# A change to a kernel

A Trainium2 kernel in raw Bass. Each change is traced through the code before it is run; then its result is given, and at the end why.

## The inputs

From the reference program:

~~~python
kernel_name = 'mk_decoder_postln_d1_seqx_r8_f72ed7'
~~~

The reference program's inputs, by name, type and shape:

~~~text
x: float32 [16, 64, 128]
ctx_1024: float32 [16, 64, 128]
L0_attn_W1: float32 [128, 384]
L0_attn_b1: float32 [384]
L0_attn_W2: float32 [128, 128]
L0_attn_b2: float32 [128]
L0_xattn_wq: float32 [128, 128]
L0_xattn_bq: float32 [128]
L0_xattn_wk: float32 [128, 128]
L0_xattn_bk: float32 [128]
L0_xattn_wv: float32 [128, 128]
L0_xattn_bv: float32 [128]
L0_xattn_wo: float32 [128, 128]
L0_xattn_bo: float32 [128]
L0_ffn_norm1_w: float32 [128]
L0_ffn_Wq: float32 [128, 128]
L0_ffn_Wk: float32 [128, 32]
L0_ffn_Wv: float32 [128, 32]
L0_ffn_Wo: float32 [128, 128]
L0_ffn_norm2_w: float32 [128]
L0_ffn_router_w: float32 [128, 8]
L0_ffn_router_b: float32 [8]
L0_ffn_W1: float32 [8, 128, 512]
L0_ffn_b1: float32 [8, 512]
L0_ffn_W2: float32 [8, 128, 512]
L0_ffn_b2: float32 [8, 512]
L0_ffn_W3: float32 [8, 512, 128]
L0_ffn_b3: float32 [8, 128]
~~~

## The kernel

This version passes the check below. Parts that the changes do not touch are left out, as marked.

~~~python
from contextlib import ExitStack
import numpy as np
import concourse.bass as bass
from concourse import mybir
F32 = mybir.dt.float32
BF16 = mybir.dt.bfloat16
I32 = mybir.dt.int32
ALU = mybir.AluOpType
ACT = mybir.ActivationFunctionType
AX = mybir.AxisListType
P = 128
D = 128
S = 64
B = 16
NT = B * S // P
HD = 8
NP = 8
FF = 512
NE = 8
SCALE = float(HD) ** -0.5
STAGES = 3
STEPS = STAGES * NT
RT_EXP = 12
LN_EPS = 1e-5
RMS_EPS = 1e-6
NG = 26
NJ = 24
C_ID = 0
C_I2 = C_ID + P
C_MASK = C_I2 + S
C_COS = C_MASK + 512
C_SIN = C_COS + D
C_MA = C_SIN + D
C_M8 = C_MA + 2
C_IOTA = C_M8 + NP
C_TRI = C_IOTA + P
C_J = C_TRI + P
C_K = C_J + NG
C_LT = C_K + NE
C_P = C_LT + NE * NE
C_T = C_P + 1
C_ORD = C_T + 2 * NT
C_END = C_ORD + NE
def decoder_kernel(nc, t_in, consts, out):
    ctx = ExitStack()
    with ctx:
        def sb(name, shape, dt=F32):
            return ctx.enter_context(nc.sbuf_tensor(name, shape, dt))
        def sem(name):
            return ctx.enter_context(nc.semaphore(name))
        bank = [ctx.enter_context(nc.psum_tensor(f"bank{i}", [P, 512], F32)) for i in range(8)]
        ps_score = [bank[0], bank[1]]
        ps_pt = [bank[2], bank[3]]
        ps_xt, ps_qkv, ps_o, ps_y = bank[4], bank[5], bank[6], bank[7]
        ps_v = ps_xt[:, 2 * P:3 * P]
        cst = sb("cst", [P, C_END])
        ident = cst[:, C_ID:C_ID + P]
        fold2 = cst[:, C_I2:C_I2 + S]
        mask_a = cst[:, C_MA:C_MA + 2]
        mask_p = cst[:, C_M8:C_M8 + NP]
        ident_bf = sb("ident_bf", [P, P], BF16)
        mask_bf = sb("mask_bf", [P, 512], BF16)
# ... lines 63 to 71 left out
        wx_raw = sb("wx_raw", [P, 4, D])
        wkv_raw = sb("wkv_raw", [P, 2, 32])
        w_q = sb("w_q", [P, 3, D])
        w_k = sb("w_k", [P, 3, D])
        w_v = sb("w_v", [P, 3, D])
        w_o = sb("w_o", [P, 3, D])
        bias_col = sb("bias_col", [P, 3, 3])
        bias_qa = sb("bias_qa", [P, 3, 2])
        bias_row = sb("bias_row", [P, 2, D])
        w_norm = sb("w_norm", [P, 2, D])
        rope_c = sb("rope_c", [P, D])
        rope_s = sb("rope_s", [P, D])
        xt = sb("xt", [P, 2, 2, P])
        q2 = sb("q2", [P, 3, 2, 2, S])
        kt = sb("kt", [P, 2, P])
        k2 = sb("k2", [P, 3, 2, NP, S])
        vbd = sb("vbd", [P, 4, 2, 4, 2, 17])
        s_sb = sb("s_sb", [P, 2, 512])
        p_sb = sb("p_sb", [P, 2, 512])
        pt_sb = sb("pt_sb", [P, 2, 512])
        smax = sb("smax", [P, 2, NP])
        rsum = sb("rsum", [P, 2, 2 * NP])
        o_sb = sb("o_sb", [P, 2, 2, NP, 2, HD])
        ot_sb = sb("ot_sb", [P, 2, P])
        res = sb("res", [P, 2, D])
        stats = sb("stats", [P, 2, 6])
        mv = sb("mv", [P, 2, 2])
        rstd = sb("rstd", [P, 2, 4])
        half_neg = sb("half_neg", [P, 1])
        all_in = sb("all_in", [P, 1])
        rope_a = sb("rope_a", [P, D])
        rope_b = sb("rope_b", [P, D])
        sq = sb("sq", [P, D])
        w1 = sb("w1", [P, NE, FF])
        w2 = sb("w2", [P, NE, FF])
        w3 = sb("w3", [P, NE, 4, D])
        rw = sb("rw", [P, NE])
        rb = sb("rb", [P, NE])
        b_raw = sb("b_raw", [NE, 2 * FF + D])
        b_hi = sb("b_hi", [NE, 2 * FF + D], BF16)
        b_mid = sb("b_mid", [NE, 2 * FF + D], BF16)
        b_lo = sb("b_lo", [NE, 2 * FF + D], BF16)
        b_row = sb("b_row", [3, NE, 2 * FF + D], BF16)
        xm = sb("xm", [P, NT, D])
        xmt = sb("xmt", [P, NT, D])
        logit = sb("logit", [P, NT, NE])
        rt = sb("rt", [P, 8, NT, NE])
        rv = sb("rv", [P, 8, NT])
        sel = sb("sel", [P, NT, NE], BF16)
        tri_bf = sb("tri_bf", [P, P], BF16)
        iota_bf = sb("iota_bf", [P, P], BF16)
        all1_bf = sb("all1_bf", [P, P], BF16)
        over = sb("over", [P, NE, NE])
        n_tiles = sb("n_tiles", [P, NE])
        first = sb("first", [P, NE])
        ex_f = sb("ex_f", [1, NJ, NE])
# ... lines 128 to 130 left out
        last_i = sb("last_i", [1, 2], I32)
        dest = sb("dest", [P, NT, NE])
        slot_f = sb("slot_f", [P, 2, NT])
        slot_i = sb("slot_i", [P, 2, NT], I32)
        part_i = sb("part_i", [P, 2, 2 * NT], I32)
        part_f = sb("part_f", [P, 2, 2 * NT])
        lo_hot = sb("lo_hot", [P, 2 * NT, P], BF16)
        hi_hot = sb("hi_hot", [P, 2 * NT, NG])
        hi_p = sb("hi_p", [P, 2 * NT, NG], BF16)
        hi_t = sb("hi_t", [P, 2 * NT, NG], BF16)
        tok_i = sb("tok_i", [P, NG], I32)
        xs = sb("xs", [P, 2, P])
        xgt = sb("xgt", [P, 2, P])
# ... lines 144 to 168 left out
        c_bqa = sem("c_bqa")
        c_rope = sem("c_rope")
        c_resb = sem("c_resb")
        c_bparts = sem("c_bparts")
        c_half = sem("c_half")
        c_hot = sem("c_hot")
        pe_wx = sem("pe_wx")
# ... lines 176 to 212 left out
        d_rt = sem("d_rt")
        a_rt = sem("a_rt")
        pe_rank = sem("pe_rank")
        pe_tok = sem("pe_tok")
        d_sel = sem("d_sel")
        d_ex = sem("d_ex")
        d_xs = sem("d_xs")
        d_hot = sem("d_hot")
        d_tok = sem("d_tok")
        xm_out = sem("xm_out")
        y_zero = sem("y_zero")
        y_out_s = sem("y_out_s")
        g_all = sem("g_all")
        g_gather = sem("g_gather")
# ... lines 227 to 238 left out
        xm_d = nc.dram_tensor("xm_scratch", (NT * P, D), F32, kind="Internal").ap()
        y_d = nc.dram_tensor("y_scratch", (NJ * P, D), F32, kind="Internal").ap()
        block = ctx.enter_context(nc.Block())
        def rstd_sum(n):
            return mv[:, n % 2, 0:1]
        def cnt_rs(n):
            return n + 1 if n < NT else (NT + 2 * (n - NT + 1) if n < 2 * NT else 3 * NT + (n - 2 * NT + 1))
        @block.sync
        def _(sp):
# ... lines 248 to 250 left out
            sp.dma_start(w_o[:, 0, :], t_in["L0_attn_W2"]).then_inc(in_w, 16)
            b1 = t_in["L0_attn_b1"].rearrange("(h c d) -> c h d", c=3, d=HD)
            for c in range(3):
                sp.dma_start(bias_col[:, 0, c:c + 1], b1[c].rearrange("h (d u) -> h d u", u=1)).then_inc(in_b, 16)
            for c, n in enumerate(("bq", "bk", "bv")):
                sp.dma_start(bias_col[:, 1, c:c + 1],
                             t_in["L0_xattn_" + n].rearrange("(d u) -> d u", u=1)).then_inc(in_b, 16)
# ... lines 258 to 264 left out
            sp.dma_start(rb[:, :], t_in["L0_ffn_router_b"].rearrange("(a e) -> a e", a=1)
                         .to_broadcast([P, NE])).then_inc(in_moe, 16)
            sp.wait_ge(c_bparts, 5)
            for k, part in enumerate((b_hi, b_mid, b_lo)):
                sp.dma_start(b_row[k:k + 1, :, :], part[:, :]).then_inc(in_brow, 16)
            sp.wait_ge(c_zero, 7)
            sp.dma_start(y_d.rearrange("(a q) e -> q a e", q=P), eo[:, :, :]).then_inc(y_zero, 16)
# ... lines 272 to 274 left out
            sp.wait_ge(y_zero, 16)
            sp.wait_ge(d_ex, 1)
            last = sp.value_load(last_i[0:1, 0:1], min_val=NT - 1, max_val=NJ // 2 - 1)
            with sp.Fori(0, last + 1) as i:
                sp.wait_ge(d_eo, 2 * i + 2)
                sp.dma_start(y_d.rearrange("(a q) e -> q a e", q=P)[:, bass.ds(i * 2, 2), :],
                             eo[:, bass.ds(i * 2, 2), :]).then_inc(y_out_s, 16)
            for t in range(NT):
                sp.wait_ge(d_fin, t + 1)
                sp.dma_start(out.rearrange(tiles, c=2)[:, t, :], y_out[:, t, :]).then_inc(out_done, 16)
            sp.wait_ge(out_done, 16 * NT)
        MOE_LOADS = 16 * (2 + NE + 2)
        @block.gpsimd
        def _(pool):
            g = nc.gpsimd
            g.memset(half_neg[:, :], -0.5).then_inc(c_half, 1)
            pool.wait_ge(in_cst, 16)
            pool.wait_ge(in_w, 32)
            wv = w_raw[:, :].rearrange("e (h c d) -> e c h d", c=3, d=HD)
            for c, w in enumerate((w_q, w_k, w_v)):
                g.tensor_copy(w[:, 0, :].rearrange("e (h d) -> e h d", d=HD), wv[:, c]).then_inc(c_wq, 1)
            pool.wait_ge(in_b, 96)
            pool.wait_ge(c_zero, 6)
            for s in range(3):
                for a in range(2):
                    g.tensor_tensor(bias_qa[:, s, a:a + 1], bias_col[:, s, 0:1], mask_a[:, a:a + 1],
                                    ALU.mult).then_inc(c_bqa, 1)
            def first_residual():
                pool.wait_ge(in_x, 16)
                pool.wait_ge(in_w3rd, 16 * 11)
                g.tensor_tensor(res_b[:, 0, :, :], x_tok[:, :, :],
                                bias_row[:, 0:1, :].to_broadcast([P, NT, D]), ALU.add).then_inc(c_resb, 1)
            def late_setup():
                g.tensor_tensor(rope_c[:, :], cst[:, C_COS:C_COS + D], w_norm[:, 0, :], ALU.mult).then_inc(c_rope, 1)
                g.tensor_tensor(rope_s[:, :], cst[:, C_SIN:C_SIN + D], w_norm[:, 0, :], ALU.mult).then_inc(c_rope, 1)
                for i, w in enumerate((w_k, w_v)):
                    g.tensor_copy(w[:, 2, :].rearrange("e (g r d) -> e g r d", r=4, d=HD),
                                  wkv_raw[:, i, :].rearrange("e (g u d) -> e g u d", u=1, d=HD)
                                  .to_broadcast([P, 4, 4, HD])).then_inc(c_wq, 1)
                g.tensor_copy(b_hi[:, :], b_raw[:, :]).then_inc(c_bparts, 1)
                pool.wait_ge(c_bparts, 1)
                g.tensor_tensor(b_raw[:, :], b_raw[:, :], b_hi[:, :], ALU.subtract).then_inc(c_bparts, 1)
                pool.wait_ge(c_bparts, 2)
                g.tensor_copy(b_mid[:, :], b_raw[:, :]).then_inc(c_bparts, 1)
                pool.wait_ge(c_bparts, 3)
                g.tensor_tensor(b_raw[:, :], b_raw[:, :], b_mid[:, :], ALU.subtract).then_inc(c_bparts, 1)
                pool.wait_ge(c_bparts, 4)
                g.tensor_copy(b_lo[:, :], b_raw[:, :]).then_inc(c_bparts, 1)
            def expand_keys(n):
                pool.wait_ge(a_k, n + 1)
                if n >= 3:
                    pool.wait_ge(pe_s, 2 * (n - 2))
                g.tensor_tensor(
                    k2[:, n % 3, :, :, :],
                    kt[:, n % 2, :].rearrange("c (b u k) -> c b u k", b=2, u=1).to_broadcast([P, 2, NP, S]),
                    mask_p.rearrange("c (v p u) -> c v p u", v=1, u=1).to_broadcast([P, 2, NP, S]),
                    ALU.mult).then_inc(g_k2, 1)
            links = [0]
            def link():
                links[0] += 1
                pool.wait_ge(g_rq, links[0])
            def row_scale(n):
                s, i = n // NT, n % 2
                r = rstd[:, i, :]
                if s < 2:
                    pool.wait_ge(d_mv, n + 1)
                    if n >= 2:
                        pool.wait_ge(d_x, n - 1)
                        if n - 2 >= NT:
                            pool.wait_ge(d_ra, 2 * (n - 2 - NT + 1))
                    g.tensor_scalar(r[:, 0:1], mv[:, i, 1:2], LN_EPS, None, ALU.add).then_inc(g_rq, 1)
                    link()
                    g.tensor_tensor(r[:, 1:2], r[:, 0:1], half_neg[:, :], ALU.pow).then_inc(g_rs, 1)
                    if s == 1:
                        pool.wait_ge(g_rs, cnt_rs(n) - 1)
                        g.tensor_tensor(r[:, 2:3], r[:, 1:2], r[:, 1:2], ALU.mult).then_inc(g_rq, 1)
                        link()
                        g.tensor_tensor(r[:, 2:3], r[:, 2:3], mv[:, i, 1:2], ALU.mult).then_inc(g_rq, 1)
                        link()
                        g.tensor_scalar(r[:, 2:3], r[:, 2:3], RMS_EPS, None, ALU.add).then_inc(g_rq, 1)
                        link()
                        g.tensor_tensor(r[:, 3:4], r[:, 2:3], half_neg[:, :], ALU.pow).then_inc(g_rs, 1)
                else:
                    pool.wait_ge(a_sq, n - 2 * NT + 1)
                    pool.wait_ge(d_ra, 2 * NT)
                    if n - 2 >= 2 * NT:
                        pool.wait_ge(d_xm, n - 2 - 2 * NT + 1)
                    g.tensor_scalar(r[:, 0:1], rstd_sum(n), 1.0 / D, RMS_EPS, ALU.mult, ALU.add).then_inc(g_rq, 1)
                    link()
                    g.tensor_tensor(r[:, 1:2], r[:, 0:1], half_neg[:, :], ALU.pow).then_inc(g_rs, 1)
            def add_bias(n):
                if n < NT:
                    pool.wait_ge(d_x, n + 1)
                    g.tensor_tensor(res_b[:, 1, n, :], x1[:, n, :], bias_row[:, 1, :], ALU.add).then_inc(c_resb, 1)
            def last_scale(t):
                pool.wait_ge(d_fmv, t + 1)
                g.tensor_scalar(frstd[:, t, 0:1], fmv[:, t, 1:2], LN_EPS, None, ALU.add).then_inc(g_frs, 1)
                pool.wait_ge(g_frs, 2 * t + 1)
                g.tensor_tensor(frstd[:, t, 1:2], frstd[:, t, 0:1], half_neg[:, :], ALU.pow).then_inc(g_frs, 1)
            expand_keys(0)
            expand_keys(1)
            first_residual()
            for it in range(STEPS + 3):
                if it >= 3:
                    row_scale(it - 3)
                if it + 2 < STEPS:
                    expand_keys(it + 2)
                if it >= 4:
                    add_bias(it - 4)
                if it == 3:
                    late_setup()
            for t in range(NT):
                pool.wait_ge(d_res, 2 * NT + t + 1)
                g.tensor_tensor(base[:, t, :], h3[:, t, :], x2[:, t, :], ALU.add).then_inc(c_base, 1)
            pool.wait_ge(xm_out, 16 * NT)
            pool.wait_ge(d_tok, 1)
            for j in range(NG):
                pool.indirect_dma_start(xg[:, j, :], None, xm_d[:, :],
                                        bass.IndirectOffsetOnAxis(ap=tok_i[:, j:j + 1], axis=0)).then_inc(g_gather, 16)
                if j % 2 == 1:
                    pool.wait_ge(g_gather, 16 * (j + 1))
            last = pool.value_load(last_i[0:1, 0:1], min_val=NT - 1, max_val=NJ // 2 - 1)
            pool.wait_ge(y_out_s, last * 16 + 16)
            g.tensor_tensor(all_in[:, :], half_neg[:, :], half_neg[:, :], ALU.mult).then_inc(g_all, 1)
            pool.wait_ge(g_all, 1)
            for t in range(NT):
                for k in range(2):
                    pool.indirect_dma_start(yg[:, 2 * t + k, :], None, y_d[:, :],
                                            bass.IndirectOffsetOnAxis(ap=slot_i[:, k, t:t + 1], axis=0)).then_inc(g_yg[t], 16)
                if t >= 2:
                    last_scale(t - 2)
            last_scale(NT - 2)
            last_scale(NT - 1)
        @block.tensor
        def _(pe):
            mm = nc.tensor.matmul
            def turn(o, i, idn):
                return mm(o, i, idn, start=True, stop=True, is_transpose=True)
            def turn_x(n):
                s, t = n // NT, n % NT
                if s == 0:
                    pe.wait_ge(in_x, 16)
                elif s == 1:
                    pe.wait_ge(d_x, t + 1)
                    pe.wait_ge(in_ctx, 16)
                else:
                    pe.wait_ge(d_xr, 2 * (t + 1))
                if n >= 1:
# ... lines 423 to 429 left out
            def project(n):
# ... lines 431 to 440 left out
                if n == 2 * NT:
                    pe.wait_ge(c_wq, 5)
                kv = xt[:, i, 1 if s == 1 else 0, :]
                mm(ps_qkv[:, 0:P], w_q[:, s, :], xt[:, i, 0, :], start=True, stop=True)
                mm(ps_qkv[:, P:2 * P], w_k[:, s, :], kv, start=True, stop=True)
                mm(ps_v, kv, w_v[:, s, :], start=True, stop=True).then_inc(pe_qkv, 1)
            def scores(n, b):
                m, i = 2 * n + b, n % 3
                if b == 0:
                    pe.wait_ge(a_q, 2 * (n + 1))
                    pe.wait_ge(g_k2, n + 1)
                if m >= 2:
                    pe.wait_ge(d_s, m - 1)
                mm(ps_score[b][:, :], ident_bf[:, :], mask_bf[:, :], start=True, stop=False)
                mm(ps_score[b][:, :], q2[:, i, b, :, :].rearrange("c a q -> c (a q)"),
                   k2[:, i, b, :, :].rearrange("c p k -> c (p k)"), start=False, stop=True).then_inc(pe_s, 1)
            def turn_p(n, b):
                m = 2 * n + b
                pe.wait_ge(a_p, m + 1)
                if m >= 2:
                    pe.wait_ge(a_pt, m - 1)
                for j in range(4):
                    k = turn(ps_pt[b][:, j * P:(j + 1) * P], p_sb[:, b, j * P:(j + 1) * P], ident)
                k.then_inc(pe_pt, 1)
            def values(n, b):
                m, i = 2 * n + b, n % 4
                pe.wait_ge(a_pt, m + 1)
                if b == 0:
                    pe.wait_ge(d_v, 4 * (n + 1))
                    if n >= 1:
                        pe.wait_ge(d_o, 2 * n)
                for j in range(4):
                    c = b * 136 + j * 34
                    k = mm(ps_o[:, c:c + 34], pt_sb[:, b, j * P:(j + 1) * P],
                           vbd[:, i, b, j, :, :].rearrange("k p c -> k (p c)"), start=True, stop=True)
                k.then_inc(pe_o, 1)
            def turn_o(n):
                i = n % 2
                pe.wait_ge(d_o, 2 * (n + 1))
                if n >= 1:
                    pe.wait_ge(d_res, n)
                for b in range(2):
                    k = mm(ps_y[:, b * S:(b + 1) * S], o_sb[:, i, b, :, :, :].rearrange("q p a d -> q (p a d)"),
                           fold2, start=True, stop=True)
                k.then_inc(pe_ot, 1)
            def out_proj(n):
                s, i = n // NT, n % 2
                pe.wait_ge(a_ot, n + 1)
                mm(ps_y[:, P:2 * P], ot_sb[:, i, :], w_o[:, s, :], start=True, stop=True).then_inc(pe_y, 1)
            def route_turn(h):
                for t in range(4 * h, 4 * h + 4):
                    pe.wait_ge(d_xm, t + 1)
                    k = turn(ps_pt[h][:, (t % 4) * P:(t % 4 + 1) * P], xm[:, t, :], ident)
                k.then_inc(pe_rt_turn, 1)
            def route_logits(h):
                pe.wait_ge(a_rt_copy, h + 1)
                pe.wait_ge(in_moe, MOE_LOADS)
                for t in range(4 * h, 4 * h + 4):
                    k = mm(ps_qkv[:, t * NE:(t + 1) * NE], xmt[:, t, :], rw[:, :], start=True, stop=True)
                k.then_inc(pe_lg, 1)
# ... lines 501 to 533 left out
            route_logits(1)
            ps_rank, ps_count, ps_tok = bank[6][:, 0:NT * NE], bank[6][:, NT * NE:NT * NE + NE], bank[7][:, 0:NG]
            pe.wait_ge(d_sel, 1)
            pe.wait_ge(c_hot, 3)
            mm(ps_rank, tri_bf[:, :], sel[:, :, :].rearrange("q t e -> q (t e)"), start=True, stop=False)
            for t in range(NT - 1):
                u = NT - 1 - t
                mm(bank[6][:, (t + 1) * NE:NT * NE], all1_bf[:, :],
                   sel[:, t:t + 1, :].to_broadcast([P, u, NE]), start=False, stop=(t == NT - 2))
            for t in range(NT):
                k = mm(ps_count, all1_bf[:, :], sel[:, t, :], start=(t == 0), stop=(t == NT - 1))
            k.then_inc(pe_rank, 1)
            pe.wait_ge(d_hot, 2)
            for c in range(2 * NT):
                pe.wait_ge(d_hot, 3 + c)
                mm(ps_tok, lo_hot[:, c, :], hi_p[:, c, :], start=(c == 0), stop=False)
                k = mm(ps_tok, lo_hot[:, c, :], hi_t[:, c, :], start=False, stop=(c == 2 * NT - 1))
            k.then_inc(pe_tok, 1)
            ps_h1, ps_h2 = [bank[0], bank[2]], [bank[1], bank[3]]
            ps_ht, ps_e, ps_xgt = bank[4], [bank[5], bank[6]], bank[7]
            def turn_slots():
                for u in range(2):
                    k = turn(ps_xgt[:, u * P:(u + 1) * P], xs[:, u, :], ident)
                k.then_inc(pe_xgt, 1)
            def up(u, e):
                for dst, w, c in ((ps_h1, w1, 0), (ps_h2, w2, FF)):
                    mm(dst[u][:, :], xgt[:, u, :], w[:, bass.ds(e, 1), :].rearrange("d a f -> d (a f)"),
                       start=True, stop=False)
                    mm(dst[u][:, :], ones_bf[:, :],
                       b_row[:, bass.ds(e, 1), c:c + FF].rearrange("d a f -> d (a f)"),
                       start=False, stop=True).then_inc(pe_h, 1)
            def turn_h(u):
                for c in range(4):
                    k = turn(ps_ht[:, c * P:(c + 1) * P], hh[:, u, c * P:(c + 1) * P], ident)
                k.then_inc(pe_ht, 1)
            def down(u, e):
                dst = ps_e[u][:, 0:D]
                for c in range(4):
                    mm(dst, ht[:, u, c * P:(c + 1) * P], w3[:, bass.ds(e, 1), c, :].rearrange("d a f -> d (a f)"),
                       start=(c == 0), stop=False)
                mm(dst, ones_bf[:, :], b_row[:, bass.ds(e, 1), 2 * FF:2 * FF + D].rearrange("d a f -> d (a f)"),
                   start=False, stop=True).then_inc(pe_e, 1)
            def experts_of(i):
                w = pe.value_load(quad_i[0:1, bass.ds(i, 1)], min_val=0, max_val=NE ** 4 - 1)
                return tuple(pe.snap((w >> 3 * k) & 7) for k in range(4))
            pe.wait_ge(in_brow, 48)
            pe.wait_ge(in_moe, MOE_LOADS)
            pe.wait_ge(d_ex, 1)
            pe.wait_ge(d_tok, 1)
            ea, eb, _, _ = experts_of(0)
            last = pe.value_load(last_i[0:1, 0:1], min_val=NT - 1, max_val=NJ // 2 - 1)
# ... lines 585 to 617 left out
        def _(act):
            A = nc.scalar.activation
            act.dma_start(cst[:, :], consts).then_inc(in_cst, 16)
            for c, n in enumerate(("wq", "wk", "wv", "wo")):
                act.dma_start(wx_raw[:, c, :], t_in["L0_xattn_" + n]).then_inc(in_wx, 16)
            for r, n in ((bias_row[:, 0, :], "L0_attn_b2"), (bias_row[:, 1, :], "L0_xattn_bo"),
                         (w_norm[:, 0, :], "L0_ffn_norm1_w"), (w_norm[:, 1, :], "L0_ffn_norm2_w")):
                act.dma_start(r, t_in[n].rearrange("(a e) -> a e", a=1).to_broadcast([P, D])).then_inc(in_w3rd, 16)
            act.dma_start(w_q[:, 2, :], t_in["L0_ffn_Wq"]).then_inc(in_w3rd, 16)
            act.dma_start(w_o[:, 2, :], t_in["L0_ffn_Wo"]).then_inc(in_w3rd, 16)
            act.dma_start(wkv_raw[:, 0, :], t_in["L0_ffn_Wk"]).then_inc(in_w3rd, 16)
            act.dma_start(wkv_raw[:, 1, :], t_in["L0_ffn_Wv"]).then_inc(in_w3rd, 16)
            act.dma_start(b_raw[:, 0:FF], t_in["L0_ffn_b1"]).then_inc(in_w3rd, 16)
            act.dma_start(b_raw[:, FF:2 * FF], t_in["L0_ffn_b2"]).then_inc(in_w3rd, 16)
            act.dma_start(b_raw[:, 2 * FF:], t_in["L0_ffn_b3"]).then_inc(in_w3rd, 16)
            def copy_xt(n):
                act.wait_ge(pe_xt, n + 1)
                if n >= 2:
                    act.wait_ge(pe_qkv, n - 1)
                w = 2 if n // NT == 1 else 1
                A(xt[:, n % 2, 0:w, :].rearrange("c x t -> c (x t)"), ps_xt[:, 0:w * P], ACT.Copy).then_inc(a_xt, 1)
            def copy_qk(n):
# ... lines 640 to 651 left out
            def exponent(n, b):
                m = 2 * n + b
                act.wait_ge(d_s, m + 1)
                if m >= 2:
                    act.wait_ge(pe_pt, m - 1)
                A(p_sb[:, b, :], s_sb[:, b, :], ACT.Exp, scale=SCALE).then_inc(a_p, 1)
            def copy_pt(n, b):
                m = 2 * n + b
                act.wait_ge(pe_pt, m + 1)
                if m >= 2:
                    act.wait_ge(pe_o, m - 1)
                A(pt_sb[:, b, :], ps_pt[b][:, :], ACT.Copy).then_inc(a_pt, 1)
            def copy_ot(n):
                s = n // NT
                act.wait_ge(pe_ot, n + 1)
                if n >= 2:
                    act.wait_ge(pe_y, n - 1)
                A(ot_sb[:, n % 2, :], ps_y[:, 0:P], ACT.Identity, bias=bias_col[:, s, 2:3]).then_inc(a_ot, 1)
            def square(n):
                t = n - 2 * NT
                act.wait_ge(d_res, n + 1)
                if t >= 1:
                    act.wait_ge(a_sq, t)
                if t >= 2:
                    act.wait_ge(g_rs, cnt_rs(n - 2))
                A(sq[:, :], h3[:, t, :], ACT.Square, accum_out=mv[:, n % 2, 0:1]).then_inc(a_sq, 1)
# ... lines 678 to 680 left out
            act.wait_ge(pe_wx, 1)
            for c, w in enumerate((w_q, w_k, w_v, w_o)):
                k = A(w[:, 1, :], ps_pt[0][:, c * P:(c + 1) * P], ACT.Copy)
            k.then_inc(a_wx, 1)
            copy_xt(1)
            copy_qk(1)
            for it in range(STEPS + 3):
                if it - 3 >= 2 * NT:
                    square(it - 3)
                if it + 2 < STEPS:
                    copy_xt(it + 2)
                if it < STEPS:
                    exponent(it, 0)
                if 1 <= it <= STEPS:
                    copy_pt(it - 1, 0)
                    copy_pt(it - 1, 1)
                if it < STEPS:
                    exponent(it, 1)
                if 2 <= it < STEPS + 2:
                    copy_ot(it - 2)
                if it + 2 < STEPS:
                    copy_qk(it + 2)
            for h in range(2):
                act.wait_ge(pe_rt_turn, h + 1)
                A(xmt[:, 4 * h:4 * h + 4, :].rearrange("c t q -> c (t q)"), ps_pt[h][:, :], ACT.Copy).then_inc(a_rt_copy, 1)
            act.wait_ge(d_rt, RT_EXP)
            A(rv[:, 3, :], rv[:, 2, :], ACT.Exp).then_inc(a_rt, 1)
            ps_h1 = [bank[0], bank[2]]
            def copy_slots(u):
                A(xgt[:, u, :], bank[7][:, u * P:(u + 1) * P], ACT.Copy).then_inc(a_xgt, 1)
            def gate(u):
                A(silu[:, u, :], ps_h1[u][:, :], ACT.Silu).then_inc(a_silu, 1)
            def copy_ht(u):
                A(ht[:, u, :], bank[4][:, :], ACT.Copy).then_inc(a_ht, 1)
            act.wait_ge(pe_xgt, 1)
            copy_slots(0)
            copy_slots(1)
            act.wait_ge(pe_h, 1)
            gate(0)
            act.wait_ge(pe_xgt, 2)
            act.wait_ge(pe_h, 2)
            copy_slots(0)
            act.wait_ge(pe_h, 3)
            gate(1)
            act.wait_ge(pe_h, 4)
            copy_slots(1)
            act.wait_ge(pe_ht, 1)
            copy_ht(0)
            act.wait_ge(d_ex, 1)
            last = act.value_load(last_i[0:1, 0:1], min_val=NT - 1, max_val=NJ // 2 - 1)
            with act.Fori(0, last) as i:
                act.wait_ge(pe_h, 4 * i + 5)
                act.wait_ge(d_hh, 2 * i + 1)
                gate(0)
# ... lines 735 to 748 left out
        def _(dve):
            v = nc.vector
            def row_max(n, b):
                m = 2 * n + b
                dve.wait_ge(pe_s, m + 1)
                if m >= 2:
                    dve.wait_ge(d_s, m - 1)
                v.tensor_reduce(smax[:, b, :], ps_score[b][:, :].rearrange("q (p k) -> q p k", k=S),
                                AX.X, ALU.max).then_inc(d_mx, 1)
            def minus_max(n, b):
                m = 2 * n + b
                dve.wait_ge(d_mx, m + 1)
                if m >= 2:
                    dve.wait_ge(a_p, m - 1)
                v.tensor_tensor(s_sb[:, b, :].rearrange("q (p k) -> q p k", k=S),
                                ps_score[b][:, :].rearrange("q (p k) -> q p k", k=S),
                                smax[:, b, :].rearrange("q (p u) -> q p u", u=1).to_broadcast([P, NP, S]),
                                ALU.subtract).then_inc(d_s, 1)
            def copy_v(n):
                i = n % 4
                dve.wait_ge(pe_qkv, n + 1)
                if n == 0:
                    dve.wait_ge(c_zero, 6)
                if n >= 4:
                    dve.wait_ge(pe_o, 2 * (n - 3))
                for b in range(2):
                    for p2 in range(2):
                        v.tensor_copy(vbd[p2 * S:(p2 + 1) * S, i, b, :, p2, 0:16],
                                      ps_v[b * S:(b + 1) * S, :]
                                      .rearrange("k (j p c) -> k j p c", p=2, c=16)[:, :, p2, :]).then_inc(d_v, 1)
            def norm_o(n):
# ... lines 780 to 783 left out
                o = ps_o[:, 0:272].rearrange("q (b p c) -> q b p c", b=2, c=17)
                v.reciprocal(rsum[:, i, :].rearrange("q (b p u) -> q b p u", b=2, u=1),
                             o[:, :, :, 16:17]).then_inc(d_rs, 1)
                dve.wait_ge(d_rs, n + 1)
                if n >= 2:
                    dve.wait_ge(pe_ot, n - 1)
                for a in range(2):
                    q = slice(a * S, (a + 1) * S)
                    v.tensor_tensor(o_sb[q, i, :, :, a, :], o[q, :, :, a * HD:(a + 1) * HD],
                                    rsum[q, i, :].rearrange("q (b p u) -> q b p u", b=2, u=1)
                                    .to_broadcast([S, 2, NP, HD]), ALU.mult).then_inc(d_o, 1)
            def add_res(n):
                s, t, i = n // NT, n % NT, n % 2
                dve.wait_ge(pe_y, n + 1)
                if s < 2:
                    dve.wait_ge(c_resb, 1 if s == 0 else t + 2)
                    if n >= 2:
                        dve.wait_ge(d_x, n - 1)
                    v.tensor_tensor(res[:, i, :], ps_y[:, P:2 * P], res_b[:, s, t, :], ALU.add).then_inc(d_res, 1)
                    dve.wait_ge(d_res, n + 1)
                    v.bn_stats(stats[:, i, :], res[:, i, :]).then_inc(d_st, 1)
# ... lines 805 to 807 left out
                    v.bn_aggr(mv[:, i, :], stats[:, i, :]).then_inc(d_mv, 1)
                else:
                    dve.wait_ge(d_x, NT + t + 1)
                    v.tensor_tensor(h3[:, t, :], ps_y[:, P:2 * P], x2[:, t, :], ALU.add).then_inc(d_res, 1)
            def finish(n):
                s, t, i = n // NT, n % NT, n % 2
                dve.wait_ge(g_rs, cnt_rs(n))
                if s < 2:
                    v.tensor_scalar((x1, x2)[s][:, t, :], res[:, i, :], mv[:, i, 0:1], rstd[:, i, 1:2],
                                    ALU.subtract, ALU.mult).then_inc(d_x, 1)
                if s == 1:
                    dve.wait_ge(d_x, n + 1)
                    if t == 0:
                        dve.wait_ge(c_rope, 2)
                    if t >= 1:
                        dve.wait_ge(d_xr, 2 * t)
                    for r, w in ((rope_a, rope_c), (rope_b, rope_s)):
                        v.scalar_tensor_tensor(r[:, :], x2[:, t, :], rstd[:, i, 3:4], w[:, :],
                                               ALU.mult, ALU.mult).then_inc(d_ra, 1)
                    dve.wait_ge(d_ra, 2 * (t + 1))
                    ra = rope_a[:, :].rearrange("q (h e) -> q h e", e=2)
                    rbb = rope_b[:, :].rearrange("q (h e) -> q h e", e=2)
                    half = D // 2
                    v.tensor_tensor(xr[:, t, 0:half], ra[:, :, 0], rbb[:, :, 1], ALU.subtract).then_inc(d_xr, 1)
                    v.tensor_tensor(xr[:, t, half:D], rbb[:, :, 0], ra[:, :, 1], ALU.add).then_inc(d_xr, 1)
                if s == 2:
                    v.scalar_tensor_tensor(xm[:, t, :], h3[:, t, :], rstd[:, i, 1:2], w_norm[:, 1, :],
                                           ALU.mult, ALU.mult).then_inc(d_xm, 1)
            v.memset(vbd[:, :, :, :, :, :], 0.0).then_inc(c_zero, 1)
            v.memset(o_sb[:, :, :, :, :, :], 0.0).then_inc(c_zero, 1)
# ... lines 838 to 845 left out
            v.tensor_copy(ident_bf[:, :], ident).then_inc(c_bf, 1)
            v.tensor_copy(mask_bf[:, :], cst[:, C_MASK:C_MASK + 512]).then_inc(c_bf, 1)
            v.tensor_copy(tri_bf[:, :], cst[:, C_TRI:C_TRI + P]).then_inc(c_hot, 1)
            v.tensor_copy(iota_bf[:, :], cst[:, C_IOTA:C_IOTA + P]).then_inc(c_hot, 1)
            copy_v(0)
            copy_v(1)
# ... lines 852 to 866 left out
            def link(ins):
                chain[0] += 1
                ins.then_inc(d_rt, 1)
                dve.wait_ge(d_rt, chain[0])
            dve.wait_ge(pe_lg, 2)
            full = [P, NT, NE]
            lg = logit[:, :, :]
            def bc(ap):
                return ap.rearrange("q (t u) -> q t u", u=1).to_broadcast(full)
            dve.wait_ge(in_moe, MOE_LOADS)
            v.tensor_tensor(lg, ps_qkv[:, 0:NT * NE].rearrange("q (t e) -> q t e", e=NE), rb[:, :].rearrange("q (u e) -> q u e", u=1).to_broadcast(full),
                            ALU.add).then_inc(d_lg, 1)
            dve.wait_ge(d_lg, 1)
            order = cst[:, C_ORD:C_ORD + NE].rearrange("q (u e) -> q u e", u=1).to_broadcast(full)
            def pick(src, vmax, one_hot):
                link(v.tensor_reduce(vmax, src, AX.X, ALU.max))
                link(v.tensor_tensor(rt[:, 0, :, :], src, bc(vmax), ALU.is_equal))
                link(v.tensor_tensor(rt[:, 1, :, :], rt[:, 0, :, :], order, ALU.mult))
                link(v.tensor_reduce(rv[:, 7, :], rt[:, 1, :, :], AX.X, ALU.max))
                link(v.tensor_tensor(one_hot, rt[:, 1, :, :], bc(rv[:, 7, :]), ALU.is_equal))
            pick(lg, rv[:, 0, :], rt[:, 2, :, :])
            link(v.scalar_tensor_tensor(rt[:, 3, :, :], rt[:, 2, :, :], -3.0e38, lg, ALU.mult, ALU.add))
            pick(rt[:, 3, :, :], rv[:, 1, :], rt[:, 4, :, :])
            link(v.tensor_tensor(rv[:, 2, :], rv[:, 1, :], rv[:, 0, :], ALU.subtract))
            assert chain[0] == RT_EXP, chain
            v.tensor_tensor(sel[:, :, :], rt[:, 2, :, :], rt[:, 4, :, :], ALU.add).then_inc(d_sel, 1)
            dve.wait_ge(a_rt, 1)
            link(v.tensor_scalar(rv[:, 4, :], rv[:, 3, :], 1.0, None, ALU.add))
            link(v.reciprocal(rv[:, 5, :], rv[:, 4, :]))
            link(v.tensor_tensor(rv[:, 6, :], rv[:, 3, :], rv[:, 5, :], ALU.mult))
            dve.wait_ge(pe_rank, 1)
            sq8 = [P, NE, NE]
            def rows(c, n):
                return cst[:, c:c + n].rearrange("q (u e) -> q u e", u=1)
            link(v.tensor_tensor(over[:, :, :],
                                 bank[6][:, NT * NE:NT * NE + NE].rearrange("q (e u) -> q e u", u=1).to_broadcast(sq8),
                                 rows(C_K, NE).to_broadcast(sq8), ALU.is_gt))
            link(v.tensor_reduce(n_tiles[:, :], over[:, :, :], AX.X, ALU.add))
            link(v.tensor_tensor(over[:, :, :], rows(C_LT, NE * NE).rearrange("q u (e f) -> q (u e) f", f=NE),
                                 n_tiles[:, :].rearrange("q (u e) -> q u e", u=1).to_broadcast(sq8), ALU.mult))
            link(v.tensor_reduce(first[:, :], over[:, :, :], AX.X, ALU.add))
            link(v.scalar_tensor_tensor(dest[:, :, :], first[:, :].rearrange("q (u e) -> q u e", u=1).to_broadcast(full),
                                        float(P), bank[6][:, 0:NT * NE].rearrange("q (t e) -> q t e", e=NE),
                                        ALU.mult, ALU.add))
            for k in range(2):
                link(v.tensor_tensor(rt[:, k, :, :], rt[:, 2 + 2 * k, :, :], dest[:, :, :], ALU.mult))
                link(v.tensor_reduce(slot_f[:, k, :], rt[:, k, :, :], AX.X, ALU.add))
            sf = slot_f[:, :, :].rearrange("q k t -> q (k t)")
            si = slot_i[:, :, :].rearrange("q k t -> q (k t)")
            link(v.tensor_copy(si, sf))
            link(v.tensor_scalar(part_i[:, 0, :], si, P - 1, None, ALU.bitwise_and))
            link(v.tensor_scalar(part_i[:, 1, :], si, 7, None, ALU.logical_shift_right))
            link(v.tensor_copy(part_f[:, :, :], part_i[:, :, :]))
            hot = [P, 2 * NT, NG]
            link(v.tensor_tensor(hi_hot[:, :, :], rows(C_J, NG).to_broadcast(hot),
                                 part_f[:, 1, :].rearrange("q (c u) -> q c u", u=1).to_broadcast(hot), ALU.is_equal))
            v.tensor_scalar(hi_p[:, :, :], hi_hot[:, :, :], cst[:, C_P:C_P + 1], None, ALU.mult).then_inc(d_hot, 1)
            v.tensor_tensor(hi_t[:, :, :], hi_hot[:, :, :],
                            cst[:, C_T:C_T + 2 * NT].rearrange("q (c u) -> q c u", u=1).to_broadcast(hot),
                            ALU.mult).then_inc(d_hot, 1)
            dve.wait_ge(c_hot, 3)
            for c in range(2 * NT):
                v.tensor_scalar(lo_hot[:, c, :], iota_bf[:, :], part_f[:, 0, c:c + 1], None,
                                ALU.is_equal).then_inc(d_hot, 1)
            ex = [1, NJ, NE]
            link(v.tensor_tensor(ex_f[:, :, :], first[0:1, :].rearrange("q (u e) -> q u e", u=1).to_broadcast(ex),
                                 cst[0:1, C_J:C_J + NJ].rearrange("q (j u) -> q j u", u=1).to_broadcast(ex), ALU.is_le))
            link(v.tensor_reduce(ex_n[:, :], ex_f[:, :, :], AX.X, ALU.add))
            link(v.tensor_scalar(ex_n[:, :], ex_n[:, :], -1.0, None, ALU.add))
            ex_pair = ex_n[:, :].rearrange("o (i u) -> o i u", u=2)
            link(v.scalar_tensor_tensor(quad_f[:, 0, :], ex_pair[:, :, 1], float(NE), ex_pair[:, :, 0],
                                        ALU.mult, ALU.add))
            link(v.scalar_tensor_tensor(quad_f[:, 1, 0:NJ // 2 - 1], quad_f[:, 0, 1:NJ // 2], float(NE * NE),
                                        quad_f[:, 0, 0:NJ // 2 - 1], ALU.mult, ALU.add))
            link(v.tensor_copy(quad_i[:, 0:NJ // 2 - 1], quad_f[:, 1, 0:NJ // 2 - 1]))
            link(v.scalar_tensor_tensor(last_i[:, 1:2], first[0:1, NE - 1:NE], -1.0, n_tiles[0:1, NE - 1:NE],
                                        ALU.add, ALU.add))
            v.tensor_scalar(last_i[:, 0:1], last_i[:, 1:2], 1, None, ALU.logical_shift_right).then_inc(d_ex, 1)
            dve.wait_ge(pe_tok, 1)
            v.tensor_copy(tok_i[:, :], bank[7][:, 0:NG]).then_inc(d_tok, 1)
            ps_h2, ps_e = [bank[1], bank[3]], [bank[5], bank[6]]
            def take_slots(j):
                v.tensor_scalar(xs[:, :, :], xg[:, bass.ds(j, 2), :], 0.0, None, ALU.add).then_inc(d_xs, 1)
            def hidden(u):
                v.tensor_tensor(hh[:, u, :], ps_h2[u][:, :], silu[:, u, :], ALU.mult).then_inc(d_hh, 1)
            def keep_out(u, j):
                v.tensor_scalar(eo[:, bass.ds(j, 1), :].rearrange("q a e -> q (a e)"), ps_e[u][:, 0:D],
                                0.0, None, ALU.add).then_inc(d_eo, 1)
            dve.wait_ge(g_gather, 32)
            take_slots(0)
            dve.wait_ge(g_gather, 64)
            dve.wait_ge(pe_xgt, 1)
            take_slots(2)
            for u in range(2):
                dve.wait_ge(a_silu, u + 1)
                dve.wait_ge(pe_h, 2 * u + 2)
                hidden(u)
            dve.wait_ge(y_zero, 16)
            dve.wait_ge(d_ex, 1)
            last = dve.value_load(last_i[0:1, 0:1], min_val=NT - 1, max_val=NJ // 2 - 1)
            with dve.Fori(0, last) as i:
                dve.wait_ge(g_gather, 32 * i + 96)
                dve.wait_ge(pe_xgt, i + 2)
                take_slots(2 * i + 4)
                dve.wait_ge(a_silu, 2 * i + 3)
                dve.wait_ge(pe_h, 4 * i + 6)
# ... lines 973 to 986 left out
            def step(ins):
                fin[0] += 1
                ins.then_inc(d_st, 1)
                dve.wait_ge(d_st, fin[0])
            def normalise(t):
                dve.wait_ge(g_frs, 2 * (t + 1))
                v.tensor_scalar(y_out[:, t, :], acc[:, t, :], fmv[:, t, 0:1], frstd[:, t, 1:2],
                                ALU.subtract, ALU.mult).then_inc(d_fin, 1)
            dve.wait_ge(c_base, NT)
            for t in range(NT):
                dve.wait_ge(g_yg[t], 32)
                step(v.scalar_tensor_tensor(acc[:, t, :], yg[:, 2 * t, :], rv[:, 5, t:t + 1], base[:, t, :],
                                            ALU.mult, ALU.add))
                step(v.scalar_tensor_tensor(acc[:, t, :], yg[:, 2 * t + 1, :], rv[:, 6, t:t + 1], acc[:, t, :],
                                            ALU.mult, ALU.add))
                step(v.bn_stats(fstats[:, t, :], acc[:, t, :]))
                v.bn_aggr(fmv[:, t, :], fstats[:, t, :]).then_inc(d_fmv, 1)
# ... lines 1004 to 1006 left out
def _consts():
# ... lines 1008 to 1010 left out
    c[r, C_I2 + r % S] = 1
    q, k = r[:, None] % S, np.arange(512)[None, :] % S
    c[:, C_MASK:C_MASK + 512] = np.where(k <= q, 0.0, -1e30)
    half = P // 2
    theta = (np.float32(1.0) / np.float32(10000.0) ** (np.arange(half, dtype=np.float32) / np.float32(half)))
    ang = (r % S).astype(np.float32)[:, None] * theta[None, :].astype(np.float32)
    c[:, C_COS:C_COS + P] = np.repeat(np.cos(ang), 2, axis=1)
    c[:, C_SIN:C_SIN + P] = np.repeat(np.sin(ang), 2, axis=1)
    c[r, C_MA + (r // HD) % 2] = 1
    c[r, C_M8 + r // (2 * HD)] = 1
    c[:, C_IOTA:C_IOTA + P] = r
    c[:, C_TRI:C_TRI + P] = r[:, None] < r[None, :]
    c[:, C_J:C_J + NG] = np.arange(NG)
    c[:, C_K:C_K + NE] = P * np.arange(NE)
    e = np.arange(NE)
    c[:, C_LT:C_LT + NE * NE] = (e[None, :] < e[:, None]).ravel()
    c[:, C_P] = r
    c[:, C_T:C_T + 2 * NT] = P * (np.arange(2 * NT) % NT)
    c[:, C_ORD:C_ORD + NE] = NE - e
    return c
def kernel(**inputs):
# ... lines 1032 to 1035 left out
    for name, a in inputs.items():
        a = np.ascontiguousarray(a)
        arrays["in_" + name] = a
        t_in[name] = nc.dram_tensor("in_" + name, a.shape, mybir.dt.from_np(a.dtype), kind="ExternalInput").ap()
    arrays["in_consts"] = _consts()
    consts = nc.dram_tensor("in_consts", (P, C_END), F32, kind="ExternalInput").ap()
    out = nc.dram_tensor("out", (B, S, D), F32, kind="ExternalOutput").ap()
# ... lines 1043 to 1046 left out
~~~

## The check

Each version is built for the chip and then run in the instruction-level simulator with its race detector on. The run must end, and the outputs must be finite and agree with the reference within bounds. A version can fail by a data race, a semaphore race, a deadlock, NaN or inf, wrong values, a read of memory that it has not written, or a refusal by the build. The simulator fills memory that was never written with NaN and refuses most reads of bytes that still belong to an earlier tile.

## Change 1, to the kernel above

~~~diff
--- before.py
+++ after.py
@@ -98,6 +98,7 @@
         mv = sb("mv", [P, 2, 2])
         rstd = sb("rstd", [P, 2, 4])
         half_neg = sb("half_neg", [P, 1])
+        silu_first = sb("silu_first", [P, 1])
         all_in = sb("all_in", [P, 1])
         rope_a = sb("rope_a", [P, D])
         rope_b = sb("rope_b", [P, D])
@@ -304,22 +305,22 @@
                 pool.wait_ge(in_w3rd, 16 * 11)
                 g.tensor_tensor(res_b[:, 0, :, :], x_tok[:, :, :],
                                 bias_row[:, 0:1, :].to_broadcast([P, NT, D]), ALU.add).then_inc(c_resb, 1)
-            def late_setup():
-                g.tensor_tensor(rope_c[:, :], cst[:, C_COS:C_COS + D], w_norm[:, 0, :], ALU.mult).then_inc(c_rope, 1)
-                g.tensor_tensor(rope_s[:, :], cst[:, C_SIN:C_SIN + D], w_norm[:, 0, :], ALU.mult).then_inc(c_rope, 1)
-                for i, w in enumerate((w_k, w_v)):
-                    g.tensor_copy(w[:, 2, :].rearrange("e (g r d) -> e g r d", r=4, d=HD),
-                                  wkv_raw[:, i, :].rearrange("e (g u d) -> e g u d", u=1, d=HD)
+            def late_setup(i):
+                if i < 2:
+                    r, c = ((rope_c, C_COS), (rope_s, C_SIN))[i]
+                    g.tensor_tensor(r[:, :], cst[:, c:c + D], w_norm[:, 0, :], ALU.mult).then_inc(c_rope, 1)
+                elif i < 4:
+                    g.tensor_copy((w_k, w_v)[i - 2][:, 2, :].rearrange("e (g r d) -> e g r d", r=4, d=HD),
+                                  wkv_raw[:, i - 2, :].rearrange("e (g u d) -> e g u d", u=1, d=HD)
                                   .to_broadcast([P, 4, 4, HD])).then_inc(c_wq, 1)
-                g.tensor_copy(b_hi[:, :], b_raw[:, :]).then_inc(c_bparts, 1)
-                pool.wait_ge(c_bparts, 1)
-                g.tensor_tensor(b_raw[:, :], b_raw[:, :], b_hi[:, :], ALU.subtract).then_inc(c_bparts, 1)
-                pool.wait_ge(c_bparts, 2)
-                g.tensor_copy(b_mid[:, :], b_raw[:, :]).then_inc(c_bparts, 1)
-                pool.wait_ge(c_bparts, 3)
-                g.tensor_tensor(b_raw[:, :], b_raw[:, :], b_mid[:, :], ALU.subtract).then_inc(c_bparts, 1)
-                pool.wait_ge(c_bparts, 4)
-                g.tensor_copy(b_lo[:, :], b_raw[:, :]).then_inc(c_bparts, 1)
+                else:
+                    if i > 4:
+                        pool.wait_ge(c_bparts, i - 4)
+                    part = (b_hi, b_mid, b_lo)[(i - 4) // 2]
+                    if i % 2 == 0:
+                        g.tensor_copy(part[:, :], b_raw[:, :]).then_inc(c_bparts, 1)
+                    else:
+                        g.tensor_tensor(b_raw[:, :], b_raw[:, :], part[:, :], ALU.subtract).then_inc(c_bparts, 1)
             def expand_keys(n):
                 pool.wait_ge(a_k, n + 1)
                 if n >= 3:
@@ -381,8 +382,8 @@
                     expand_keys(it + 2)
                 if it >= 4:
                     add_bias(it - 4)
-                if it == 3:
-                    late_setup()
+                if 3 <= it < 12:
+                    late_setup(it - 3)
             for t in range(NT):
                 pool.wait_ge(d_res, 2 * NT + t + 1)
                 g.tensor_tensor(base[:, t, :], h3[:, t, :], x2[:, t, :], ALU.add).then_inc(c_base, 1)
@@ -705,6 +706,8 @@
                 A(xmt[:, 4 * h:4 * h + 4, :].rearrange("c t q -> c (t q)"), ps_pt[h][:, :], ACT.Copy).then_inc(a_rt_copy, 1)
             act.wait_ge(d_rt, RT_EXP)
             A(rv[:, 3, :], rv[:, 2, :], ACT.Exp).then_inc(a_rt, 1)
+            act.wait_ge(c_half, 1)
+            A(silu_first[:, :], half_neg[:, :], ACT.Silu)
             ps_h1 = [bank[0], bank[2]]
             def copy_slots(u):
                 A(xgt[:, u, :], bank[7][:, u * P:(u + 1) * P], ACT.Copy).then_inc(a_xgt, 1)
@@ -890,10 +893,6 @@
             link(v.tensor_tensor(rv[:, 2, :], rv[:, 1, :], rv[:, 0, :], ALU.subtract))
             assert chain[0] == RT_EXP, chain
             v.tensor_tensor(sel[:, :, :], rt[:, 2, :, :], rt[:, 4, :, :], ALU.add).then_inc(d_sel, 1)
-            dve.wait_ge(a_rt, 1)
-            link(v.tensor_scalar(rv[:, 4, :], rv[:, 3, :], 1.0, None, ALU.add))
-            link(v.reciprocal(rv[:, 5, :], rv[:, 4, :]))
-            link(v.tensor_tensor(rv[:, 6, :], rv[:, 3, :], rv[:, 5, :], ALU.mult))
             dve.wait_ge(pe_rank, 1)
             sq8 = [P, NE, NE]
             def rows(c, n):
@@ -908,9 +907,10 @@
             link(v.scalar_tensor_tensor(dest[:, :, :], first[:, :].rearrange("q (u e) -> q u e", u=1).to_broadcast(full),
                                         float(P), bank[6][:, 0:NT * NE].rearrange("q (t e) -> q t e", e=NE),
                                         ALU.mult, ALU.add))
-            for k in range(2):
-                link(v.tensor_tensor(rt[:, k, :, :], rt[:, 2 + 2 * k, :, :], dest[:, :, :], ALU.mult))
-                link(v.tensor_reduce(slot_f[:, k, :], rt[:, k, :, :], AX.X, ALU.add))
+            both = [P, 2, NT, NE]
+            link(v.tensor_tensor(rt[:, 0:2, :, :], rt[:, 2:6:2, :, :],
+                                 dest[:, :, :].rearrange("q (u t) e -> q u t e", u=1).to_broadcast(both), ALU.mult))
+            link(v.tensor_reduce(slot_f[:, :, :], rt[:, 0:2, :, :], AX.X, ALU.add))
             sf = slot_f[:, :, :].rearrange("q k t -> q (k t)")
             si = slot_i[:, :, :].rearrange("q k t -> q (k t)")
             link(v.tensor_copy(si, sf))
@@ -928,6 +928,8 @@
             for c in range(2 * NT):
                 v.tensor_scalar(lo_hot[:, c, :], iota_bf[:, :], part_f[:, 0, c:c + 1], None,
                                 ALU.is_equal).then_inc(d_hot, 1)
+            dve.wait_ge(pe_tok, 1)
+            v.tensor_copy(tok_i[:, :], bank[7][:, 0:NG]).then_inc(d_tok, 1)
             ex = [1, NJ, NE]
             link(v.tensor_tensor(ex_f[:, :, :], first[0:1, :].rearrange("q (u e) -> q u e", u=1).to_broadcast(ex),
                                  cst[0:1, C_J:C_J + NJ].rearrange("q (j u) -> q j u", u=1).to_broadcast(ex), ALU.is_le))
@@ -942,8 +944,10 @@
             link(v.scalar_tensor_tensor(last_i[:, 1:2], first[0:1, NE - 1:NE], -1.0, n_tiles[0:1, NE - 1:NE],
                                         ALU.add, ALU.add))
             v.tensor_scalar(last_i[:, 0:1], last_i[:, 1:2], 1, None, ALU.logical_shift_right).then_inc(d_ex, 1)
-            dve.wait_ge(pe_tok, 1)
-            v.tensor_copy(tok_i[:, :], bank[7][:, 0:NG]).then_inc(d_tok, 1)
+            dve.wait_ge(a_rt, 1)
+            link(v.tensor_scalar(rv[:, 4, :], rv[:, 3, :], 1.0, None, ALU.add))
+            link(v.reciprocal(rv[:, 5, :], rv[:, 4, :]))
+            link(v.tensor_tensor(rv[:, 6, :], rv[:, 3, :], rv[:, 5, :], ALU.mult))
             ps_h2, ps_e = [bank[1], bank[3]], [bank[5], bank[6]]
             def take_slots(j):
                 v.tensor_scalar(xs[:, :, :], xg[:, bass.ds(j, 2), :], 0.0, None, ALU.add).then_inc(d_xs, 1)
~~~

### Trace

1. The diff, in its order.
 - New SBUF tensor `silu_first` `[P, 1]`.
 - `late_setup` becomes `late_setup(i)`, one operation per call: `rope_c`/`rope_s` (`c_rope`), `w_k`/`w_v` slice 2 (`c_wq`), `b_hi`/`b_mid`/`b_lo` (`c_bparts`).
 - Its call moves from `it == 3` to `3 <= it < 12`.
 - ACT gains `act.wait_ge(c_half, 1)` and a Silu of `half_neg` into `silu_first`.
 - On DVE the three `rv[:, 4..6]` links and the `a_rt` wait move from after `sel` to after `d_ex`.
 - The two-trip loop on `rt`/`slot_f` becomes one multiply and one reduce.
 - The `pe_tok` wait and the `tok_i` copy (bank 7, `d_tok`) move from after the `d_ex` increment to before the `ex_f` link.

2. `silu_first`: four bytes per partition, so growth is small. It is written by ACT and read by nobody. Its input `half_neg` is written by `g.memset(half_neg[:, :], -0.5).then_inc(c_half, 1)`, and the ACT wait on `c_half` covers that write. Its neighbours are the Exp on `rv` and `copy_slots` on `xgt`; neither shares bytes with it. No hazard.

3. `late_setup(i)` by hand, with i = it - 3.
 - it=3: `rope_c`. it=4: `rope_s`, so `c_rope` = 2.
 - it=5, 6: `w_k[:, 2]` from `wkv_raw[:, 0]`, `w_v[:, 2]` from `wkv_raw[:, 1]`; `c_wq` goes 3 to 5.
 - it=7 (i=4): `b_hi` copy, no wait. it=8 (i=5): wait 1, part index 0, subtract `b_hi`. it=9 (i=6): wait 2, index 1, `b_mid` copy. it=10 (i=7): wait 3, index 1, subtract `b_mid`. it=11 (i=8): wait 4, index 2, `b_lo` copy; `c_bparts` = 5.
 
 This is the old sequence with the old waits, and inputs are covered by `pool.wait_ge(in_w3rd, 16 * 11)`: ACT issues 4 + 2 + 2 + 3 = 11 such loads.

4. Can the later schedule deadlock? `finish(8)` waits `c_rope` 2, given at Pool it=4, while `row_scale(8)` runs at it=11; the Pool does not need `finish(8)` before it=4. `project(16)` waits `c_wq` 5, given at it=6, where the Pool has called at most `expand_keys(8)`, needing `a_k` 9. SP stands at `sp.wait_ge(c_bparts, 5)` until it=11; the printed SP lines after it carry `b_row`, the zeroing of `y_d` and the outputs. Lines 272 to 274 are left out; the printed Pool waits up to it=11 name none of the semaphores those printed later transfers raise. No cycle is seen.

5. ACT's Exp: `act.wait_ge(d_rt, RT_EXP)`. The chain reaches 12 after 5 + 1 + 5 + 1 links, and the assert still stands there. DVE now runs on to links 13 and later without waiting for Exp. Can one of them overwrite `rv[:, 2]` or `rv[:, 3]`? The links up to `d_ex` write `over`, `n_tiles`, `first`, `dest`, `rt`, `slot_*`, `part_*`, `hi_hot`, `ex_*`, `quad_*` and `last_i`, none in `rv`. Since every link waits for its own count, link 13 cannot be the increment that first satisfies 12. The moved `rv` reads follow `dve.wait_ge(a_rt, 1)`, and the last link finishes `rv[:, 6]` before the final loop uses it. Closed.

6. The merged multiply. `rt[:, 2:6:2]` selects 2 and 4, the two one-hots; shape `[P, 2, 8, 8]`. `dest` becomes `[P, 1, 8, 8]`, broadcast to 2. The output `rt[:, 0:2]` is disjoint from both. Three free dimensions are what `norm_o` already gives a DVE `tensor_tensor` with `[S, 2, NP, HD]`. The reduce on the innermost axis gives `[P, 2, 8]`, the shape of `slot_f`. Values match the old loop for k = 0 and 1, and each link waits before the next read.

7. The moved `tok_i` copy, PE side. Before `pe_tok` PE needs `d_hot` up to 3 + 15 = 18. DVE issues 2 + 16 = 18 increments before its new wait on `pe_tok`, and PE waits on `d_ex` only after `k.then_inc(pe_tok, 1)`. No cycle. Bank 7 is read after the last matmul, and PE then waits `d_tok` before going on.

8. The moved copy, consumers of `d_tok`. Formerly DVE ran: write `last_i[:, 0:1]` (`d_ex`), then `tok_i` (`d_tok`). A waiter on `d_tok` therefore stood behind the `last_i` write in DVE's FIFO queue. Now `d_tok` is raised before `ex_f`, `ex_n`, `quad_f`, `quad_i` and both `last_i` columns are even computed. Which engine reads `last_i` with only `d_tok` behind it? SP, PE, ACT and DVE each have a `wait_ge(d_ex, 1)` before their `value_load`. The Pool has this:
 `pool.wait_ge(xm_out, 16 * NT)`, `pool.wait_ge(d_tok, 1)`, the 26 gathers, then `last = pool.value_load(last_i[0:1, 0:1], ...)`.
 There is no `d_ex` wait on it.

9. Does something in between order it? The gather loop waits only `g_gather` at 32, 64, ... 416, raised by the Pool's own DMAs, which read `tok_i` and `xm_d`. `xm_out` concerns `xm_d`, stored from `xm`, whose values predate routing. `y_out_s`, which SP raises only after `d_ex`, is waited on after the load, with a count made from the loaded value. So no path runs from `v.tensor_scalar(last_i[:, 0:1], ...).then_inc(d_ex, 1)` to the Pool's read. The Trainium skill's overview states that engines run in parallel and meet only through semaphores; this pair has none.

10. What shows first? The gathers are waited for in 13 pairs, and the skill's DMA page puts about 2 µs of fixed cost on a DMA, so DVE's eight or so small instructions very probably finish first and the loaded value would be right. A never-written read is thus unlikely in time; the unordered pair remains for the race detector.

11. Other reads behind `d_tok`: `tok_i` is written by that very copy, and `slot_i` was written by earlier links, ahead of `d_tok`. Both stay ordered. `quad_i` is read by PE after `d_ex`.

12. Weighing: the split setup, the Silu, the merged multiply and the `rv` move all hold. The one fault is the Pool's read of `last_i`, which lost the order it had inherited from `d_tok`. It is unordered on every schedule, though the values would probably be right. The forecast is a data race on `last_i` between DVE's write and the Pool's `value_load`.

Verdict before the run: it fails with a data race (chance of passing: 6 in 100).

### Result

The version failed with a data race.

~~~text
RaceCondition: Single-core race (core 0)
READ(last_i) without proper synchronization with prior op WRITE(last_i) which is DVE instruction #441, but this READ is only synchronized with DVE instructions through #433.
Prior Instruction I-3993 : DVE TensorScalarPtr wait:S[d_rt]>=31 out=[dt.int32@last_i_set:[[2, 1], [1, 1]]] in=[dt.int32@last_i_set+1:[[2, 1], [1, 1]], 1] op0=AluOpType.logical_shift_right reverse0=False op1=AluOpType.bypass reverse1=False apply_transpose=False is_tensor_scalar_addr=False is_scalar_tensor_tensor=False is_tensor_tensor_scan=False negate_second_output=False  update:S[d_ex]++1
Current Instruction I-570 :  PL TensorLoad wait:S[g_gather]>=416 out=[R[Pool_tmp_load_last_i_569]] in=[dt.int32@last_i_set:[[2, 1], [1, 1]]] 
~~~

## Trying a fix

Steps 8 and 9 found this: the READ is the Pool's `value_load` of `last_i` after `g_gather` 416, the WRITE is DVE #441 raising `d_ex`, and synchronization through #433 reaches only the early `tok_i` copy. The Pool needs its own wait on `d_ex` before the load.

~~~diff
--- before.py
+++ after.py
@@ -395,4 +395,5 @@
                 if j % 2 == 1:
                     pool.wait_ge(g_gather, 16 * (j + 1))
+            pool.wait_ge(d_ex, 1)
             last = pool.value_load(last_i[0:1, 0:1], min_val=NT - 1, max_val=NJ // 2 - 1)
             pool.wait_ge(y_out_s, last * 16 + 16)
~~~

`d_ex` is raised once, by the very write that the message names, so the Pool's load is ordered behind it. DVE reaches that write without needing a gather: its first `g_gather` wait comes later, so no cycle arises. SP, PE, ACT and DVE already wait on `d_ex`. The remaining risk is a second race hidden by the first, in left-out lines or over `rv`; the printed order of the `rv` links speaks against it. Chance of passing: 90 in 100.

The patched version passed the check.

The pass confirms that ordering the Pool's load behind `d_ex` removes the reported race and that no second fault hid behind it in the simulator; the patched version was not run on a chip. The patch cures the fault, since the wait names the increment of the very write that the load reads. It keeps the whole change, the early `tok_i` copy and the gathers before `d_ex` included. The printed code shows no other place to mend.

## Why change 1 failed

The deciding rule comes from the overview page of the Trainium skill: engines run in parallel and are ordered only by semaphores. Before the change DVE wrote `last_i` ahead of the `tok_i` copy in its strict FIFO queue, so the Pool's `pool.wait_ge(d_tok, 1)` covered both. A chip lacks the same order; a stale `last` would set a wrong `y_out_s` wait, which is possible but unlikely after 13 waited gather pairs.

The trace in hindsight. Steps 8 and 9 decided the case, and they hold. Recounted: 26 gathers make 13 pairs and a count of 416, and step 10's "eight or so" DVE instructions are exactly eight.

Step 9's remark on `xm_out` rests on a left-out line, and step 4 leaves lines 272 to 274 open. The patched version keeps the late setup, Silu, merged multiply and `rv` move, so the check accepts what steps 2 to 7 passed. Step 10's timing was not put to a test on a chip.

To carry over. When a semaphore increment moves earlier on its engine, list every wait on it and check which other reads and writes, formerly ahead of that increment in the queue and now behind it, those waiters and the work ordered after them also relied on.
